# A change to a kernel

A Trainium2 kernel in raw Bass. Each change is traced through the code before it is run; then its result is given, and at the end why.

## The inputs

The reference program's inputs, by name, type and shape:

~~~text
x: float32 [128, 128, 256]
ctx_1024: float32 [128, 128, 256]
L0_attn_W_qkv: float32 [256, 768]
L0_attn_b_qkv: float32 [768]
L0_attn_W_proj: float32 [256, 256]
L0_attn_b_proj: float32 [256]
L0_xattn_Wi_w: float32 [8, 768]
L0_xattn_Wi_b: float32 [8]
L0_xattn_Wf_w: float32 [8, 768]
L0_xattn_Wf_b: float32 [8]
L0_xattn_gn_w: float32 [256]
L0_xattn_gn_b: float32 [256]
L0_ffn_W1: float32 [1024, 256]
L0_ffn_b1: float32 [1024]
L0_ffn_W2: float32 [256, 1024]
L0_ffn_b2: float32 [256]
L0_ffn_scale: float32 []
~~~

## The kernel

This version passes the check below. Parts that the changes do not touch are left out, as marked.

~~~python
from contextlib import ExitStack
import math
import numpy as np
import concourse.bass as bass
from concourse import mybir
F32 = mybir.dt.float32
BF16 = mybir.dt.bfloat16
F32R = mybir.dt.float32r
ACT = mybir.ActivationFunctionType
ALU = mybir.AluOpType
AX_X = mybir.AxisListType.X
P = 128
D = 256
S = 128
G = 4
N = G * S
KD = D // P
DV = D + 4
HID = 1024
H = S // 2
KH = HID // P
# ... lines 22 to 27 left out
SCALE = (D // 16) ** -0.5
# ... lines 29 to 31 left out
ORDER = (0, 2, 4, 6, 1, 3, 5, 7)
# ... lines 33 to 36 left out
class Stage:
# ... lines 38 to 40 left out
    def on(self, it):
        return not isinstance(it, int) or self.first <= it <= self.last
class Counter:
    def __init__(self, handle, stage, per, base):
        self.h, self.stage, self.per, self.base = handle, stage, per, base
    def at(self, it, k):
        if isinstance(it, int) and it < self.stage.first:
            return self.base
        if isinstance(it, int) and it > self.stage.last:
            return self.base + self.stage.steps * self.per
        return it * self.per + (self.base + k - self.stage.first * self.per)
class Chain:
# ... lines 53 to 55 left out
        self.it, self.k = it, 0
    def value(self, k):
        if isinstance(self.it, int):
# ... lines 59 to 70 left out
    def end(self, steps=1):
        assert isinstance(self.it, int) or self.k == self.per, (self.k, self.per)
        self.total += self.k * steps
def build(nc, x, ctx_in, W_qkv, b_qkv, W_proj, b_proj, Wi_w, Wi_b, Wf_w, Wf_b, gn_w, gn_b,
# ... lines 75 to 78 left out
    COMING = Stage(-1, NG - 2)
    SELF = Stage(0, NG - 1)
    CROSS = Stage(1, NG)
    FFN = Stage(2, NG + 1)
    NORMS = Stage(0, NG)
    ctx = ExitStack()
    with ctx:
# ... lines 86 to 90 left out
        def per_step(name, stage, per):
            c = Counter(sem(name), stage, per, 0 if stage is COMING else 1)
            if stage is not COMING:
                opened.append(c)
            return c
        def run(engine, step, chain=None, end=NG - 1):
            for it in range(FIRST_LOOPED):
                step(it)
            with engine.Fori(FIRST_LOOPED, end) as it:
                step(it)
                if chain is not None:
# ... lines 102 to 105 left out
        Awh, Awl = (sb(n, [P, KD, D], F32R) for n in ("Awh", "Awl"))
# ... lines 107 to 115 left out
        b1c = sb("b1c", [P, KH])
# ... lines 117 to 120 left out
        W2f = sb("W2f", [P, KH, D])
# ... lines 122 to 188 left out
        xn1h, xn1l = xn3h, xn3l
        Z = sb("Z", [P, KD, G, 32])
        tok_r = sb("tok_r", [P, S], F32R)
        tok = sb("tok", [P, S], F32R)
        Zo = sb("Zo", [P, KD, 32])
        E = sb("E", [P, 2, P])
        Er = sb("Er", [P, 2, P], F32R)
        Ef = sb("Ef", [P, 2, P], F32R)
        low_t = sb("low_t", [P, 1])
        low_e = sb("low_e", [P, 1])
        T = sb("T", [P, N], F32R)
        Ev = sb("Ev", [P, D])
        gT = sb("gT", [P, N])
        hs_all = sb("hs_all", [P, KH, N])
        ot = sb("ot", [P, G, D])
        stat = sb("stat", [P, 3, G, 6])
        mean, half_gap, ve, lv, rs0, nt, rs = (
            sb(n, [P, 3, G]) for n in ("mean", "half_gap", "ve", "lv", "rs0", "nt", "rs"))
        def bank(name):
            return ctx.enter_context(nc.psum_tensor(name, [P, 512], F32))
        TAB = [bank("TA"), bank("TB")]
        UAB = [bank("UA"), bank("UB")]
        DD = bank("DD")
        QQ = bank("QQ")
# ... lines 213 to 225 stand in the diff
        stage = QKs[:, :, :, :].rearrange("p a b c -> p (a b c)")
        wn = stage[:, 0:1536].rearrange("p (k e) -> p k e", k=KD)
        wT = stage[:, 1536:3072].rearrange("p (w k d) -> p w k d", w=3, k=KD)
        wp = stage[:, 3072:3584].rearrange("p (k o) -> p k o", k=KD)
        bB = stage[:, 3584:4096].rearrange("p (w k n) -> p w k n", w=2, k=KD)
        place = ot[:, 0, :].rearrange("p (t n) -> p t n", t=2)
        bars = ot[:, 1:3, :].rearrange("p a b -> p (a b)")[:, 0:4 * H]
        low = ot[:, 3, 0:P]
        bcol = sb("bcol", [P, 6])
        wgn = Ng[:, 0:2, :].rearrange("p a b -> p (a b)")
        wg3 = xn2T[:, :, :].rearrange("p a b -> p (a b)")[0:16, 0:3 * D]
        bp_b = sc[:, 0:D]
        RAWB = UAB + [PV, GT, DD, QQ] + UAB
        s_load_a = sem("attention_weights_loaded")
        s_load = sem("other_weights_loaded")
        s_gbias = sem("gate_biases_loaded")
        s_ident = sem("ident_made")
        s_zero = sem("zeroed")
        s_idz = sem("ident_step")
        s_set_pe = sem("setup_pe")
        s_set_v = sem("setup_dve")
        s_pre_a = sem("first_log")
        raw_mm = sem("ffn_weights_turned")
        raw_hi = sem("ffn_weights_copied")
        raw_lo = sem("ffn_weights_rest")
# ... lines 251 to 266 left out
        up_mm = per_step("up_mm", FFN, KH)
# ... lines 268 to 285 left out
        sc_ok = per_step("sc_ok", SELF, 1)
        QKs_ok = per_step("QKs_ok", CROSS, 8)
        h_ok = per_step("h_ok", FFN, KH)
# ... lines 289 to 292 left out
        xn1h_ok = per_step("xn1h_ok", COMING, KD)
        xn1l_ok = per_step("xn1l_ok", COMING, KD)
# ... lines 295 to 300 left out
        xf_ok = per_step("xf_ok", FFN, 1)
# ... lines 302 to 322 left out
        x2_ok = per_step("x2_ok", SELF, G)
# ... lines 324 to 326 left out
        ot_ok = per_step("ot_ok", FFN, G)
# ... lines 328 to 346 left out
        def _(sp):
# ... lines 348 to 359 left out
            for c in range(CB):
                load(b1c[64 * (c % 2):64 * (c % 2) + 64, c // 2:KH:2],
# ... lines 362 to 376 left out
            def t_rows(it):
                sp.wait_ge(t_ok.h, t_ok.at(it, 1))
                sp.wait_ge(up_mm.h, up_mm.at(it, 0))
                for b in range(G):
                    sp.dma_start(T[b::8, b * S:(b + 1) * S].bitcast(F32), tok[32 * b:32 * b + 4 * R, :].bitcast(F32))\
# ... lines 382 to 393 left out
            def step(it):
                if SELF.on(it):
                    sp.wait_ge(x2_ok.h, x2_ok.at(it, 0))
# ... lines 397 to 414 left out
                if not isinstance(it, int) or it + 2 < NG:
# ... lines 416 to 418 left out
                if FFN.on(it):
                    sp.wait_ge(ot_ok.h, ot_ok.at(it, G))
# ... lines 421 to 428 left out
        def _(pool):
# ... lines 430 to 488 left out
            pool.memset(T[:, :].bitcast(F32), 0.0)
            pool.memset(gbias[:, :], 0.0).then_inc(s_zero, 1)
            pool.wait_ge(s_set_v, V_BIAS)
            def step(it):
# ... lines 493 to 507 left out
                if CROSS.on(it):
                    pool.wait_ge(y_ok.h, y_ok.at(it, 1))
                    pool.wait_ge(x2_ok.h, x2_ok.at(it, 0))
# ... lines 511 to 523 left out
        def _(act):
            a = a_chain
            def ln_root(which, ready, rooted, it):
                act.wait_ge(ready.h, ready.at(it, 1))
                a.link(act, act.activation(lv[:, which, :], ve[:, which, :], ACT.Ln))
                act.activation(rs0[:, which, :], lv[:, which, :], ACT.Exp, scale=-0.5).then_inc(rooted.h, 1)
            act.preload_act_table_set(EXP_SET)
            act.wait_ge(ve_ok.h, 1)
            act.activation(lv[:, 0, :], ve[:, 0, :], ACT.Ln).then_inc(s_pre_a, 1)
            act.wait_ge(s_pre_a, 1)
            act.activation(rs0[:, 0, :], lv[:, 0, :], ACT.Exp, scale=-0.5).then_inc(rs0_ok.h, 1)
            def evac(it, mm, ok, banks, dst, free):
                for c in range(KD):
                    act.wait_ge(mm.h, mm.at(it, c + 1))
                    if c == 0:
                        for f in free:
                            act.wait_ge(f.h, f.at(it, f.per))
                    act.activation(dst[:, c, :], banks[c][:, :], ACT.Copy).then_inc(ok.h, 1)
            def apply_first(it):
                act.wait_ge(nmr_ok.h, nmr_ok.at(it, 1))
                act.wait_ge(x_loaded.h, x_loaded.at(it, 16))
                act.wait_ge(xn1T_mm.h, xn1T_mm.at(it, 0))
                for b in range(G):
                    ins = act.activation(xn1[:, b, :], xin[:, b, :], ACT.Identity, bias=nmr[:, b:b + 1],
                                         scale=rs[:, 0, b:b + 1])
# ... lines 549 to 554 stand in the diff
            def keep_v(it):
                act.wait_ge(rowterm_ok.h, rowterm_ok.at(it, 1))
                for b in range(G):
                    act.wait_ge(v_mm.h, v_mm.at(it, b + 1))
                    act.activation(V[:, b, :], VB[b][:, 0:DV], ACT.Copy).then_inc(v_ok.h, 1)
            def evac_xn2T(it):
                for c in range(KD):
                    act.wait_ge(xn2T_mm.h, xn2T_mm.at(it, c + 1))
                    if c == 0:
                        act.wait_ge(gate_mm.h, gate_mm.at(it, 0))
                        act.wait_ge(qk_mm.h, qk_mm.at(it, 0))
                    act.activation(xn2T[:, c, :], DB[1 - c][:, :], ACT.Copy).then_inc(xn2T_ok.h, 1)
            def evac_qT(it, m):
                act.wait_ge(qT_mm.h, qT_mm.at(it, m + 1))
                act.wait_ge(score_mm.h, score_mm.at(it, 1))
                act.wait_ge(c_ok.h, c_ok.at(it, 2 * G))
# ... lines 571 to 580 stand in the diff
                    for c in range(KD):
                        act.wait_ge(xn3T_mm.h, xn3T_mm.at(it, c + 1))
                        if c == 0:
                            act.wait_ge(down_mm.h, down_mm.at(it, 0))
                        act.activation(xn3T[:, c, :], (QQ, DD)[c][:, :], ACT.Copy).then_inc(xn3T_ok.h, 1)
                    for c in range(KD):
                        act.activation(xn3h[:, c, :], (QQ, DD)[c][:, :], ACT.Copy).then_inc(xn3h_ok.h, 1)
                if CROSS.on(it):
                    evac_xn2T(it)
                if FFN.on(it):
                    act.wait_ge(x3_ok.h, x3_ok.at(it, 0))
                    act.wait_ge(stored.h, stored.at(it, 0))
                    act.activation(ot[:, :, :], x3[:, :, :], ACT.Copy).then_inc(xf_ok.h, 1)
                if CROSS.on(it):
                    act.wait_ge(gate_ok.h, gate_ok.at(it, 1))
                    a.link(act, act.activation(gabs, gate[:, :], ACT.Abs))
                    a.link(act, act.activation(lsig, gabs, ACT.Exp, scale=-1.0, bias=cut[:, 0:1]))
                    act.activation(gabs, lsig, ACT.Ln, bias=1.0).then_inc(lnsig_ok.h, 1)
                if COMING.on(it):
                    ln_root(0, ve_ok, rs0_ok, it)
                if SELF.on(it):
                    act.wait_ge(score_mm.h, score_mm.at(it, 1))
                    act.wait_ge(rowterm_ok.h, rowterm_ok.at(it, 1))
                    for b in range(G):
                        ins = act.activation(sc[:, b * S:(b + 1) * S], TAB[0][:, b * S:(b + 1) * S], ACT.Identity,
                                             bias=rowterm[:, b:b + 1], scale=SCALE)
                    ins.then_inc(sc_ok.h, 1)
                if isinstance(it, int) and it == 0:
                    for i in range(4):
                        act.wait_ge(raw_mm, i + 1)
                        hi, _ = w1_parts(i)
                        act.activation(hi, w1_turned(i), ACT.Copy).then_inc(raw_hi, 1)
                if FFN.on(it):
                    act.preload_act_table(ACT.Gelu)
                def keep_qk(t):
                    act.wait_ge(qk_mm.h, qk_mm.at(it, t + 1))
                    if t == 0:
                        act.wait_ge(c_ok.h, c_ok.at(it, 0))
                    for r in (3, 1, 0, 2):
                        act.activation(QKs[:, 2 * t:2 * t + 2, r::4, :],
                                       QKB[r][:, :].rearrange("p (b f i) -> p b f i", b=2, f=2), ACT.Copy)\
                            .then_inc(QKs_ok.h, 1)
                for i, hc in enumerate(ORDER):
                    if i == 4 and CROSS.on(it):
                        keep_qk(0)
# ... lines 626 to 632 stand in the diff
                def dexp(b, hf):
                    act.wait_ge(d_mm.h, d_mm.at(it, 2 * b + hf + 1))
                    act.wait_ge(c_ok.h, c_ok.at(it, max(2 * b + hf - 1, 0)))
                    act.activation(dx[hf], DB[hf][:, :], ACT.Exp)\
                        .then_inc(dexp_ok.h, 1)
                def hs(b):
                    act.wait_ge(pv_mm.h, pv_mm.at(it, b + 1))
                    act.wait_ge(ht_mm.h, ht_mm.at(it, max(b - 1, 0)))
                    act.activation(HS[:, b % 2, :], PB[b % 2][:, 0:D], ACT.Copy).then_inc(HS_ok.h, 1)
                def ht(b):
                    act.wait_ge(ht_mm.h, ht_mm.at(it, b + 1))
                    if b >= 2:
                        act.wait_ge(ng_ok.h, ng_ok.at(it, b - 1))
                        act.wait_ge(hred_ok.h, hred_ok.at(it, b - 1))
                    act.activation(HT[:, b % 2, :, :].rearrange("p k n -> p (k n)"), PB[b % 2][:, 0:2 * (P + 4)], ACT.Copy).then_inc(HT_ok.h, 1)
                    act.wait_ge(HT_ok.h, HT_ok.at(it, b + 1))
                    act.wait_ge(hred_ok.h, hred_ok.at(it, b))
                    act.activation(sq[:, :].rearrange("p (k n) -> p k n", k=2), HT[:, b % 2, :, 0:P], ACT.Square).then_inc(sq_ok.h, 1)
                def exps():
                    act.wait_ge(y_ok.h, y_ok.at(it, 1))
                    for b in range(G):
                        ins = act.activation(y[:, b * S:(b + 1) * S], y[:, b * S:(b + 1) * S], ACT.Exp,
                                             bias=nmx[:, b:b + 1], accum_out=psums[:, b:b + 1])
                    ins.then_inc(probs_ok.h, 1)
                def PT_copy():
                    act.wait_ge(PT_mm.h, PT_mm.at(it, 1))
                    act.activation(PT[:, :], TAB[1][:, :], ACT.Copy).then_inc(PT_ok.h, 1)
                cross, own, coming = CROSS.on(it), SELF.on(it), COMING.on(it)
                if cross:
                    act.wait_ge(md_ok.h, md_ok.at(it, 1))
                    act.activation(em[0:32, :], em[0:32, :], ACT.Exp, scale=-1.0, bias=lntau[0:32, :])\
                        .then_inc(em_ok.h, 1)
                    dexp(0, 0)
                    dexp(0, 1)
                if own:
                    exps()
                if cross:
                    dexp(1, 0)
                    hs(0)
                    dexp(1, 1)
                    ht(0)
                if own:
                    PT_copy()
                if cross:
                    dexp(2, 0)
                    hs(1)
# ... lines 679 to 684 stand in the diff
                        act.activation(W2f[:, 2 * i:2 * i + 2, :],
# ... lines 686 to 705 stand in the diff
                    ln_root(slice(1 if own else 2, 3 if cross else 2), norms_ve_ok, norms_rs0_ok, it)
                if coming:
                    evac_qT(it, 1)
                if isinstance(it, int):
                    a.end()
            run(act, step, a)
        @block.vector
        def _(dve):
            v = v_chain
            setup = [0]
            def done(ins):
                setup[0] += 1
                ins.then_inc(s_set_v, 1)
                dve.wait_ge(s_set_v, setup[0])
            def ln_stats(i, X):
                for b in range(G):
                    ins = dve.bn_stats(stat[:, i, b, :], X[:, b, :])
                return ins
            def ln_moments(which, ready, link):
                even, odd = stat[:, which, :, 0:3], stat[:, which, :, 3:6]
                m, gap, e = mean[:, which, :], half_gap[:, which, :], ve[:, which, :]
                dve.tensor_tensor(m, even[..., 1], odd[..., 1], ALU.add)
# ... lines 728 to 754 left out
            def xn1_low(it):
                dve.wait_ge(up_mm.h, up_mm.at(it, KH))
                for c in range(KD):
                    dve.wait_ge(xn1h_ok.h, xn1h_ok.at(it, c + 1))
                    dve.tensor_tensor(xn1l[:, c, :], xn1T[:, c, :], xn1h[:, c, :].bitcast(F32), ALU.subtract)\
                       .then_inc(xn1l_ok.h, 1)
# ... lines 761 to 765 left out
            for w in range(3):
                n += 1
                dve.wait_ge(s_set_pe, n)
                done(dve.tensor_copy(wT[:, w, :, :].rearrange("p k d -> p (k d)"), TAB[w % 2][:, :]))
            for k in range(KD):
                n += 1
                dve.wait_ge(s_set_pe, n)
                done(dve.tensor_copy(Awh[:, k, :], UAB[k][:, 0:D]))
                done(dve.tensor_tensor(Awl[:, k, :], UAB[k][:, 0:D], Awh[:, k, :].bitcast(F32), ALU.subtract))
            for k in range(KD):
                n += 1
                dve.wait_ge(s_set_pe, n)
                done(dve.tensor_copy(Wvh[:, k, 0:D], UAB[k][:, 0:D]))
                done(dve.tensor_tensor(Wvl[:, k, 0:D], UAB[k][:, 0:D], Wvh[:, k, 0:D].bitcast(F32), ALU.subtract))
# ... lines 780 to 782 left out
            done(dve.tensor_scalar(wcol[:, :], QQ[:, KD + 1:2 * KD + 1], SCALE, None, ALU.mult))
# ... lines 784 to 786 left out
            done(dve.tensor_tensor(cvp[:, :], DD[:, D:2 * D], bp_b, ALU.add))
            done(dve.tensor_copy(cq[:, :], QQ[:, 0:KD]))
            done(dve.tensor_scalar(c0[:, :], QQ[:, KD:KD + 1], SCALE, None, ALU.mult))
# ... lines 790 to 796 left out
            done(dve.tensor_copy(WgT[:, :, 0:16], PV[:, 0:64].rearrange("p (k n) -> p k n", k=4)))
# ... lines 798 to 809 left out
            both = GT[:, :].rearrange("p (t c) -> p t c", t=2)
# ... lines 811 to 824 left out
            def step(it):
                coming, own, cross, ffn = COMING.on(it), SELF.on(it), CROSS.on(it), FFN.on(it)
                v.start(it)
                link = lambda ins: v.link(dve, ins)
                if ffn:
# ... lines 830 to 843 left out
                if ffn:
                    dve.wait_ge(gram_mm.h, gram_mm.at(it, 1))
                    dve.wait_ge(t_loaded.h, t_loaded.at(it, 0))
                    link(dve.tensor_copy(tok_r[:, :], GT[:, 0:S]))
                    dve.scalar_tensor_tensor(tok[:, :], tok_r[:, :].bitcast(F32), low_t[:, 0:1], GT[:, 0:S],
# ... lines 849 to 851 left out
                if ffn:
# ... lines 853 to 855 left out
                    dve.scalar_tensor_tensor(Ef[:, :, :], Er[:, :, :].bitcast(F32), low_e[:, 0:1], E[:, :, :],
                                             ALU.mult, ALU.add).then_inc(e_ok.h, 1)
                if coming:
                    dve.wait_ge(x_loaded.h, x_loaded.at(it, 16))
                    stats = ln_stats(0, xin)
                if cross:
                    dve.wait_ge(gate_mm.h, gate_mm.at(it, 1))
                    dve.tensor_scalar(gate[:, :], GT[:, 0:P], gbias[:, 0:1], None, ALU.add).then_inc(gate_ok.h, 1)
                if coming:
# ... lines 865 to 871 left out
                if cross:
                    dve.wait_ge(sel_mm.h, sel_mm.at(it, 1))
                    link(dve.tensor_copy(acs[:, 0:2, :].rearrange("p a n -> p (a n)"), DD[0:32, 0:2 * P]))
                    dve.tensor_tensor_scan(acs[:, 2, :], acs[:, 1, :], DD[0:32, P:2 * P], -3e38,
# ... lines 876 to 896 left out
                if coming:
# ... lines 898 to 901 left out
                if own:
                    dve.wait_ge(sc_ok.h, sc_ok.at(it, 1))
# ... lines 904 to 916 left out
                if isinstance(it, int) and it == 0:
                    for i in range(4):
                        dve.wait_ge(raw_hi, i + 1)
                        hi, lo = w1_parts(i)
                        dve.tensor_tensor(lo, w1_turned(i), hi.bitcast(F32), ALU.subtract).then_inc(raw_lo, 1)
# ... lines 922 to 927 left out
                def o_out(b):
# ... lines 929 to 931 left out
                    dve.tensor_tensor(ot[:, b, :], OB[b][:, 0:D], ot[:, b, :], ALU.add).then_inc(ot_ok.h, 1)
                def gT_copy():
                    dve.wait_ge(gT_mm.h, gT_mm.at(it, 1))
                    dve.wait_ge(adapt_mm.h, adapt_mm.at(it, 0))
                    dve.scalar_tensor_tensor(gT[:, :].rearrange("p (b s) -> p b s", b=G),
                                             GT[:, :].rearrange("p (b s) -> p b s", b=G), bias_row[:, 0:1],
# ... lines 938 to 960 left out
                def add_x2(b):
# ... lines 962 to 965 left out
                    dve.scalar_tensor_tensor(x2[:, b, :], XB[b][:, (b % 2) * D:(b % 2) * D + D],
                                             rinv[:, b:b + 1], xb[:, b, :], ALU.mult, ALU.add).then_inc(x2_ok.h, 1)
# ... lines 968 to 975 left out
                if ffn:
# ... lines 977 to 980 left out
                if cross:
                    dve.wait_ge(em_mm.h, em_mm.at(it, 1))
                    dve.tensor_copy(emT[:, :], GT[:, 0:32]).then_inc(emT_ok.h, 1)
# ... lines 984 to 986 left out
                if ffn:
# ... lines 988 to 996 left out
                if own:
                    for b in range(G):
                        add_x2(b)
                    dve.wait_ge(x2_ok.h, x2_ok.at(it, G))
# ... lines 1001 to 1010 left out
                if ffn:
# ... lines 1012 to 1022 left out
                if coming:
# ... lines 1024 to 1037 left out
                    ln_scale(norms, link)
                if cross:
                    dve.wait_ge(xn3T_mm.h, xn3T_mm.at(it, 2))
                    dve.wait_ge(e_loaded.h, e_loaded.at(it, 0))
                    dve.wait_ge(ev_loaded.h, ev_loaded.at(it, R * G * 16))
                    ln_apply(2, x3, xn3)
                if own:
                    dve.wait_ge(xn2T_mm.h, xn2T_mm.at(it, 2))
                    ln_apply(1, x2, xn2)
                if ffn:
                    o_out(2)
                    o_out(3)
                if isinstance(it, int):
                    v.end()
            run(dve, step, v)
        @block.tensor
        def _(pe):
            def transposes(it, src, banks, mm, waits, chunks=range(KD)):
                for w, k in waits:
                    pe.wait_ge(w.h, w.at(it, k))
                for c in chunks:
                    for b in range(G):
# ... lines 1060 to 1069 stand in the diff
                for b in range(G):
                    for w in (Wvh, Wvl):
# ... lines 1072 to 1092 stand in the diff
            for w in range(3):
                if w == 2:
                    pe.wait_ge(s_set_v, V_WT)
                for ec in range(KD):
                    for kd in range(KD):
                        ins = pe.transpose(TAB[w % 2][:, ec * D + kd * P:ec * D + kd * P + P],
                                           wn[:, kd, w * D + ec * P:w * D + ec * P + P], ident[:, :])
                ins.then_inc(s_set_pe, 1)
            pe.wait_ge(s_set_v, V_WT + 2)
            for k in range(KD):
                for ec in range(KD):
                    ins = pe.matmul(UAB[k][:, 0:D], wT[:, 0, ec, k * P:(k + 1) * P], wT[:, 1, ec, :],
                                    start=(ec == 0), stop=(ec == 1))
                ins.then_inc(s_set_pe, 1)
            turn_xn1(-1, TAB)
            for k in range(KD):
                pe.wait_ge(s_set_v, V_WT + 4 + 2 * k)
                for ec in range(KD):
                    ins = pe.matmul(UAB[k][:, 0:D], wT[:, 2, ec, k * P:(k + 1) * P], wp[:, ec, :],
                                    start=(ec == 0), stop=(ec == 1))
                ins.then_inc(s_set_pe, 1)
            for m in range(KD):
                for ec in range(KD):
                    pe.matmul(QQ[:, KD + 1 + m:KD + 2 + m], wT[:, 0, ec, m * P:(m + 1) * P],
                              bcol[:, 2 + ec:3 + ec], start=(ec == 0), stop=(ec == 1))
            for ec in range(KD):
                pe.matmul(DD[:, D:2 * D], bB[:, 1, ec, :], wp[:, ec, :], start=(ec == 0), stop=(ec == 1))
            for m in range(KD):
                for ec in range(KD):
                    pe.matmul(QQ[:, m:m + 1], wT[:, 1, ec, m * P:(m + 1) * P], bcol[:, ec:ec + 1],
                              start=(ec == 0), stop=(ec == 1))
            for ec in range(KD):
                ins = pe.matmul(QQ[:, KD:KD + 1], bB[:, 0, ec, :], bcol[:, ec:ec + 1], start=(ec == 0), stop=(ec == 1))
            ins.then_inc(s_set_pe, 1)
            for k in range(4):
                src = wg3[0:16, k * P:(k + 1) * P] if k < 2 else wgn[0:16, (k - 2) * P:(k - 1) * P]
                ins = pe.transpose(PV[:, 16 * k:16 * k + 16], src, ident[0:16, 0:16])
            ins.then_inc(s_set_pe, 1)
            pe.wait_ge(s_zero, 1)
            for t in range(2):
# ... lines 1133 to 1141 stand in the diff
                for i in range(4):
                    for q in range(4):
                        for c in range(2):
                            ins = pe.matmul(RAWB[i][U * c:U * c + U, q * P:(q + 1) * P],
                                            w1n[i % 2][:, q, 2 * (i // 2) + c::CB], ident[:, :],
                                            start=True, stop=True)
                    ins.then_inc(raw_mm, 1)
# ... lines 1149 to 1154 stand in the diff
                            ins = pe.matmul(RAWB[4 + i][U * c:U * c + U, kk * D + oc * P:kk * D + oc * P + P],
                                            w2n[oc][:, i * D + 2 * kk + c:(i + 1) * D:CB], ident[:, :],
                                            start=True, stop=True)
                ins.then_inc(raw_mm, 1)
            def step(it):
                coming, own, cross, ffn = COMING.on(it), SELF.on(it), CROSS.on(it), FFN.on(it)
                pe.wait_ge(emT_ok.h, emT_ok.at(it, 0))
                pe.wait_ge(gT_ok.h, gT_ok.at(it, 0))
                pe.wait_ge(ctxT_ok.h, ctxT_ok.at(it, 0))
                pe.wait_ge(qT_ok.h, qT_ok.at(it, 0))
                def gates():
                    pe.wait_ge(xn2T_ok.h, xn2T_ok.at(it, 2))
                    pe.wait_ge(t_ok.h, t_ok.at(it, 1))
                    for k in range(4):
                        src = xn2T if k < 2 else ctxT
                        for b in range(G):
                            ins = pe.matmul(GT[32 * b:32 * b + 32, 0:S], WgT[:, k, :], src[:, k % 2, b * S:(b + 1) * S],
                                            start=(k == 0), stop=(k == 3))
                    ins.then_inc(gate_mm.h, 1)
                def sums():
                    pe.wait_ge(csum_ok.h, csum_ok.at(it, 1))
                    pe.matmul(DD[0:32, P:2 * P], sel_i[:, :], csum[:, :], start=True, stop=True)
                    pe.matmul(DD[0:32, 0:P], sel_f[:, :], csum[:, :], start=True, stop=True).then_inc(sel_mm.h, 1)
                def score(b):
                    for k in range(KD):
                        ins = pe.matmul(TAB[0][:, b * S:(b + 1) * S], qT[:, k, b * S:(b + 1) * S],
                                        xn1T[:, k, b * S:(b + 1) * S], start=(k == 0), stop=(k == 1))
                    return ins
                if ffn:
                    transposes(it, xn3, [QQ, DD], xn3T_mm, [(xn_ok[2], 0), (dexp_ok, 0)])
                if own:
                    for b in range(G):
                        ins = score(b)
                    ins.then_inc(score_mm.h, 1)
                if isinstance(it, int) and it == 0:
                    turn_w1()
                    turn_w2(0)
                    turn_w2(1)
                if ffn:
                    pe.wait_ge(z_ok.h, z_ok.at(it, 1))
                    pe.wait_ge(ot_ok.h, ot_ok.at(it, 0))
                    for k in range(KD):
                        for b in range(G):
                            ins = pe.matmul(GT[32 * b:32 * b + 32, 0:S], Z[:, k, b, :],
                                            xn3T[:, k, b * S:(b + 1) * S], start=(k == 0), stop=(k == 1))
                    ins.then_inc(gram_mm.h, 1)
                def up(i):
                    hc = ORDER[i]
                    if i == 0:
                        pe.wait_ge(ot_ok.h, ot_ok.at(it, 0))
# ... lines 1205 to 1228 stand in the diff
                        pe.wait_ge(gate_ok.h, gate_ok.at(it, 1))
                    else:
                        pe.wait_ge(QKs_ok.h, QKs_ok.at(it, 4))
                    for b in range(2):
                        tok = slice((2 * t + b) * S, (2 * t + b + 1) * S)
                        for f in range(2):
                            for r in range(4):
                                lane = slice(32 * r, 32 * r + 32)
                                ins = pe.matmul(QKB[r][:, (2 * b + f) * P:(2 * b + f + 1) * P],
                                                ctxT[lane, f, tok], xn2T[lane, f, tok], start=True, stop=True)
                    ins.then_inc(qk_mm.h, 1)
                if cross:
                    turn_xn2(it)
                for i in range(4):
                    if ffn:
                        up(i)
                    if i == 0 and cross:
                        gates()
                if ffn:
                    up_adapter(0)
                if cross:
                    sums()
                for i in range(4, KH):
                    if ffn:
                        up(i)
                    if cross and i in (4, 6):
                        qk(i // 2 - 2)
                if ffn:
                    up_adapter(1)
                def down(b, part=range(KH)):
                    if part[0] == 0 and b == 0:
                        pe.wait_ge(QKs_ok.h, QKs_ok.at(it, 7))
# ... lines 1261 to 1267 stand in the diff
                            pe.wait_ge(h_ok.h, h_ok.at(it, i + 1))
                        elif b == 1 and i == 0:
                            pe.wait_ge(h_ok.h, h_ok.at(it, 5))
                        ins = pe.matmul(OB[b][:, 0:D], hs_all[:, k, b * S:(b + 1) * S], W2f[:, k, :],
                                        start=(i == 0), stop=(i == KH - 1))
                    if part[-1] == KH - 1:
                        ins.then_inc(down_mm.h, 1)
                def low_rank():
                    pe.wait_ge(zo_ok.h, zo_ok.at(it, 1))
                    pe.wait_ge(QKs_ok.h, QKs_ok.at(it, 8))
                    pe.wait_ge(h_ok.h, h_ok.at(it, KH))
                    for k in range(KD):
                        for c in range(CB):
                            ins = pe.matmul(GT[32 * c:32 * c + 32, :], Zo[:, k, :], hs_all[:, KD * c + k, :],
                                            start=(k == 0), stop=(k == 1))
                    ins.then_inc(gT_mm.h, 1)
                def adapt(b):
                    if b == 0:
                        pe.wait_ge(gT_ok.h, gT_ok.at(it, 1))
                        pe.wait_ge(ev_loaded.h, ev_loaded.at(it, R * G * 16))
                    pe.matmul(OB[b][:, 0:D], gT[:, b * S:(b + 1) * S], Ev[:, :], start=False, stop=True,
                              skip_group_check=True).then_inc(adapt_mm.h, 1)
# ... lines 1290 to 1300 left out
                def pv(b):
# ... lines 1302 to 1305 left out
                    elif b == 1:
                        pe.wait_ge(h_ok.h, h_ok.at(it, 6))
# ... lines 1308 to 1311 left out
                                        C[:, b % 2, h, :], start=True, stop=True)
                    ins.then_inc(pv_mm.h, 1)
                def turn_h(b):
                    pe.wait_ge(HS_ok.h, HS_ok.at(it, b + 1))
                    for k in range(2):
                        ins = pe.matmul(PB[b % 2][:, k * (P + 4):(k + 1) * (P + 4)], HS[:, b % 2, k * P:(k + 1) * P],
                                        centre[:, :], start=True, stop=True)
                    ins.then_inc(ht_mm.h, 1)
                def turn_em():
                    pe.wait_ge(em_ok.h, em_ok.at(it, 1))
                    pe.wait_ge(QKs_ok.h, QKs_ok.at(it, 8))
                    pe.wait_ge(gT_ok.h, gT_ok.at(it, 1))
                    pe.transpose(GT[:, 0:P], em[:, :], ident[:, :]).then_inc(em_mm.h, 1)
                def turn_probs():
                    pe.wait_ge(probs_ok.h, probs_ok.at(it, 1))
                    for b in range(G):
                        ins = pe.transpose(TAB[1][:, b * S:(b + 1) * S], y[:, b * S:(b + 1) * S], ident[:, :])
                    ins.then_inc(PT_mm.h, 1)
                def attend(b):
                    if b == 0:
                        pe.wait_ge(PT_ok.h, PT_ok.at(it, 1))
# ... lines 1333 to 1338 stand in the diff
                        ins.then_inc(px_mm.h, 1)
                if cross:
                    decay(0, 0)
                    decay(0, 1)
                if ffn:
                    down(0)
                    low_rank()
                if cross:
                    decay(1, 0)
                    pv(0)
                    decay(1, 1)
                    turn_em()
                if own:
                    turn_probs()
                if cross:
                    turn_h(0)
                    decay(2, 0)
                if ffn:
                    adapt(0)
                if cross:
                    pv(1)
                    decay(2, 1)
                if own:
                    attend(0)
                    attend(1)
                if cross:
                    turn_h(1)
                    decay(3, 0)
                if ffn:
                    down(1, range(0, 4))
                if cross:
                    pv(2)
                    decay(3, 1)
                if own:
                    attend(2)
                    attend(3)
                if cross:
                    turn_h(2)
                if ffn:
                    down(1, range(4, KH))
# ... lines 1379 to 1384 stand in the diff
                    pe.wait_ge(raw_hi, 8)
                    pe.wait_ge(raw_lo, 4)
# ... lines 1387 to 1401 stand in the diff
            run(pe, step)
LOADS_A = 6
LOADS = 2 * KD + CB + 3
V_WT = 7 + 2 + 1
V_BIAS = V_WT + 2 + 4 + 4 + 6
SETUP_V = V_BIAS + 2 + 1 + 2 + 1 + 8 + 1 + 3 + 5 + 2
def kernel(**inputs):
    import concourse.bacc as bacc
    from concourse.bass_utils import run_bass_kernel_spmd
    nc = bacc.Bacc("TRN2", target_bir_lowering=False, num_devices=1)
    names = ["x", "ctx_1024", "L0_attn_W_qkv", "L0_attn_b_qkv", "L0_attn_W_proj", "L0_attn_b_proj",
             "L0_xattn_Wi_w", "L0_xattn_Wi_b", "L0_xattn_Wf_w", "L0_xattn_Wf_b", "L0_xattn_gn_w",
             "L0_xattn_gn_b", "L0_ffn_W1", "L0_ffn_b1", "L0_ffn_W2", "L0_ffn_b2", "L0_ffn_scale"]
    arrays, args = {}, []
    for name in names:
        a = np.ascontiguousarray(inputs[name])
        if a.ndim == 0:
            a = a.reshape(1)
        arrays[name] = a
        args.append(nc.dram_tensor(name, a.shape, mybir.dt.from_np(a.dtype), kind="ExternalInput").ap())
    out = nc.dram_tensor("out", arrays["x"].shape, F32, kind="ExternalOutput").ap()
# ... lines 1423 to 1425 left out
~~~

## The check

Each version is built for the chip and then run in the instruction-level simulator with its race detector on. The run must end, and the outputs must be finite and agree with the reference within bounds. A version can fail by a data race, a semaphore race, a deadlock, NaN or inf, wrong values, a read of memory that it has not written, or a refusal by the build. The simulator fills memory that was never written with NaN and refuses most reads of bytes that still belong to an earlier tile. The race detector takes semaphore waits and drains, with what follows from them, as order. Queue order serves between TensorE's matmuls and transposes, except in the row-tile case below; on another engine it does not order a compute instruction's write after an earlier compute instruction's read, whatever the distance. It also counts as data races, when nothing orders them, two engines on one PSUM bank and 32-partition quadrant, reads included; two matmuls from different row tiles of one tiling mode into one bank and quadrant; and two Pool instructions in which different Q7 cores both read or both write the same 16 partitions, the cores being counted from each operand's start partition. A wait on an engine's compute instruction covers its earlier compute instructions. Most reads of SBUF or PSUM bytes last written under another tensor's name are refused, padding included.

## Change 1, to the kernel above

~~~diff
--- before.py
+++ after.py
@@ -213,13 +213,13 @@
         PV = bank("PV")
         GT = bank("GT")
         gabs, lsig = GT[:, P:2 * P], GT[:, 2 * P:3 * P]
-        UP = UAB + [PV, TAB[1]]
-        QKB = [TAB[0], QQ, GT, DD]
+        UP = UAB + [PV, TAB[1], TAB[0], UAB[1], PV, TAB[1]]
+        QKB = [UAB[0], QQ, GT, DD]
         DB = [DD, QQ]
         PB = [PV, UAB[1]]
-        OB = [TAB[0], UAB[0], GT, UAB[0]]
+        OB = [UAB[0], TAB[0], GT, UAB[0]]
         VB = [QQ, DD, UAB[1], PV]
-        XB = [TAB[1], TAB[1], TAB[0], TAB[0]]
+        XB = [TAB[1], TAB[1], UAB[0], UAB[0]]
         raw = hs_all[:, :, :].rearrange("p a b -> p (a b)")
         w1n = [raw[:, 1024 * i:1024 * i + 1024].rearrange("p (q d) -> p q d", q=4) for i in range(2)]
         w2n = [raw[:, 2048 + 1024 * i:3072 + 1024 * i] for i in range(2)]
@@ -549,6 +549,7 @@
                 ins.then_inc(xn_ok[0].h, 1)
             def evac_xn1T(it, banks):
                 evac(it, xn1T_mm, xn1T_ok, banks, xn1T, [score_mm])
+            def evac_xn1h(it, banks):
                 act.wait_ge(up_mm.h, up_mm.at(it, KH))
                 for c in range(KD):
                     act.activation(xn1h[:, c, :], banks[c][:, :], ACT.Copy).then_inc(xn1h_ok.h, 1)
@@ -571,10 +572,11 @@
                 act.activation(qT[:, m, :], TAB[m][:, :], ACT.Identity, bias=cq[:, m:m + 1]).then_inc(qT_ok.h, 1)
             apply_first(-1)
             evac_xn1T(-1, TAB)
+            evac_xn1h(-1, TAB)
             act.wait_ge(s_set_v, V_BIAS)
+            keep_v(-1)
             evac_qT(-1, 0)
             evac_qT(-1, 1)
-            keep_v(-1)
             def step(it):
                 a.start(it)
                 if FFN.on(it):
@@ -626,7 +628,7 @@
                         keep_qk(1)
                     if FFN.on(it):
                         act.wait_ge(up_mm.h, up_mm.at(it, i + 1))
-                        act.activation(hs_all[:, hc, :], UP[i % 4][:, :], ACT.Gelu, bias=b1c[:, hc:hc + 1])\
+                        act.activation(hs_all[:, hc, :], UP[i][:, :], ACT.Gelu, bias=b1c[:, hc:hc + 1])\
                             .then_inc(h_ok.h, 1)
                 if FFN.on(it) and CROSS.on(it):
                     act.preload_act_table_set(EXP_SET)
@@ -679,6 +681,12 @@
                     dexp(2, 1)
                 if cross:
                     ht(1)
+                if cross:
+                    dexp(3, 0)
+                    hs(2)
+                    dexp(3, 1)
+                if coming:
+                    apply_first(it)
                 if isinstance(it, int) and it == 0:
                     for i in range(4):
                         act.wait_ge(raw_mm, 5 + i)
@@ -686,20 +694,17 @@
                                        RAWB[4 + i][:, :].rearrange("p (k o) -> p k o", k=2), ACT.Copy)\
                             .then_inc(raw_hi, 1)
                 if cross:
-                    dexp(3, 0)
-                    hs(2)
-                    dexp(3, 1)
-                if coming:
-                    apply_first(it)
-                if cross:
                     ht(2)
                     hs(3)
                     ht(3)
+                if coming:
+                    evac_xn1T(it, (QQ, DD))
+                if cross:
                     act.wait_ge(harg_ok.h, harg_ok.at(it, 1))
                     a.link(act, act.activation(htmp[:, :], harg[:, :], ACT.Ln))
                     act.activation(hrs0[:, :], htmp[:, :], ACT.Exp, scale=-0.5).then_inc(hrs0_ok.h, 1)
                 if coming:
-                    evac_xn1T(it, (QQ, DD))
+                    evac_xn1h(it, (QQ, DD))
                     keep_v(it)
                     evac_qT(it, 0)
                 if own or cross:
@@ -1060,10 +1065,12 @@
                         ins = pe.transpose(banks[c][:, b * S:(b + 1) * S], src[:, b, c * P:(c + 1) * P], ident[:, :])
                     ins.then_inc(mm.h, 1)
             def turn_xn1(it, banks):
+                if isinstance(it, int) and it == 0:
+                    pe.wait_ge(raw_hi, 6)
                 transposes(it, xn1, banks, xn1T_mm, [(xn_ok[0], 1), (dexp_ok, 2 * G)])
             def turn_xn2(it):
                 transposes(it, xn2, [QQ, DD], xn2T_mm, [(xn_ok[1], 0), (xn3h_ok, 2)])
-            def project_v(it):
+            def project(it):
                 pe.wait_ge(xn1h_ok.h, xn1h_ok.at(it, KD))
                 pe.wait_ge(dexp_ok.h, dexp_ok.at(it, 2 * G))
                 pe.wait_ge(HT_ok.h, HT_ok.at(it, G))
@@ -1072,21 +1079,23 @@
                         for k in range(KD):
                             pe.matmul(VB[b][:, 0:DV], xn1h[:, k, b * S:(b + 1) * S], w[:, k, :],
                                       start=(w is Wvh and k == 0), stop=False)
+                pe.wait_ge(x2_ok.h, x2_ok.at(it, 2))
+                pe.wait_ge(ot_ok.h, ot_ok.at(it, 2))
+                for m in range(KD):
+                    for w in (Awh, Awl):
+                        for k in range(KD):
+                            pe.matmul(TAB[m][:, :], w[:, k, m * P:(m + 1) * P], xn1h[:, k, :],
+                                      start=(w is Awh and k == 0), stop=False)
                 pe.wait_ge(xn1l_ok.h, xn1l_ok.at(it, KD))
                 for b in range(G):
                     for k in range(KD):
                         ins = pe.matmul(VB[b][:, 0:DV], xn1l[:, k, b * S:(b + 1) * S], Wvh[:, k, :],
                                         start=False, stop=(k == 1))
                     ins.then_inc(v_mm.h, 1)
-            def project_q(it):
-                pe.wait_ge(x2_ok.h, x2_ok.at(it, G))
-                pe.wait_ge(xn1h_ok.h, xn1h_ok.at(it, KD))
-                pe.wait_ge(xn1l_ok.h, xn1l_ok.at(it, KD))
                 for m in range(KD):
-                    for w, xt in ((Awh, xn1h), (Awl, xn1h), (Awh, xn1l)):
-                        for k in range(KD):
-                            ins = pe.matmul(TAB[m][:, :], w[:, k, m * P:(m + 1) * P], xt[:, k, :],
-                                            start=(w is Awh and xt is xn1h and k == 0), stop=(xt is xn1l and k == 1))
+                    for k in range(KD):
+                        ins = pe.matmul(TAB[m][:, :], Awh[:, k, m * P:(m + 1) * P], xn1l[:, k, :],
+                                        start=False, stop=(k == 1))
                     ins.then_inc(qT_mm.h, 1)
             pe.wait_ge(s_ident, 1)
             pe.wait_ge(s_load_a, 16 * LOADS_A)
@@ -1133,9 +1142,8 @@
                 ins = pe.matmul(GT[:, 4 * H * t:4 * H * (t + 1)], place[:, t, :], bars[:, :], start=True, stop=True)
             ins.then_inc(s_set_pe, 1)
             pe.wait_ge(s_set_v, V_WT + 6)
-            project_q(-1)
             pe.wait_ge(s_set_v, SETUP_V)
-            project_v(-1)
+            project(-1)
             def turn_w1():
                 pe.wait_ge(s_load, 16 * LOADS)
                 pe.wait_ge(v_ok.h, v_ok.at(-1, G))
@@ -1149,6 +1157,7 @@
             def turn_w2(i):
                 if i >= 2:
                     pe.wait_ge(raw_lo, i - 1)
+                    pe.wait_ge(x2_ok.h, x2_ok.at(0, G))
                 for kk in range(2):
                     for oc in range(KD):
                         for c in range(2):
@@ -1205,24 +1214,26 @@
                         pe.wait_ge(xn3h_ok.h, xn3h_ok.at(it, 2))
                     elif i == 1:
                         pe.wait_ge(HT_ok.h, HT_ok.at(it, 0))
-                    elif i >= 4:
+                    elif i == 4:
+                        pe.wait_ge(sc_ok.h, sc_ok.at(it, 1))
+                    elif i >= 5:
                         pe.wait_ge(h_ok.h, h_ok.at(it, i - 3))
                     for w, xt in ((W1h, xn3h), (W1l, xn3h), (W1h, xn3l)):
                         for k in range(KD):
                             if i == 0 and xt is xn3l:
                                 pe.wait_ge(xn3l_ok.h, xn3l_ok.at(it, k + 1))
-                            pe.matmul(UP[i % 4][:, :], w[:, k, hc * P:(hc + 1) * P], xt[:, k, :],
+                            pe.matmul(UP[i][:, :], w[:, k, hc * P:(hc + 1) * P], xt[:, k, :],
                                       start=(w is W1h and xt is xn3h and k == 0), stop=False)
                 def up_adapter(j):
                     if j == 0:
                         pe.wait_ge(t_loaded.h, t_loaded.at(it, G * 16))
                         pe.wait_ge(e_ok.h, e_ok.at(it, 1))
                     for r in range(R):
-                        pe.matmul(UP[r][:, :], Ef[32 * r:32 * r + 32, j, :], T[32 * r:32 * r + 32, :],
+                        pe.matmul(UP[4 * j + r][:, :], Ef[32 * r:32 * r + 32, j, :], T[32 * r:32 * r + 32, :],
                                   start=False, stop=True).then_inc(up_mm.h, 1)
                 def qk(t):
                     if t == 0:
-                        pe.wait_ge(sc_ok.h, sc_ok.at(it, 1))
+                        pe.wait_ge(h_ok.h, h_ok.at(it, 1))
                         pe.wait_ge(xn3h_ok.h, xn3h_ok.at(it, 2))
                         pe.wait_ge(t_ok.h, t_ok.at(it, 1))
                         pe.wait_ge(acs_ok.h, acs_ok.at(it, 1))
@@ -1261,7 +1272,8 @@
                     elif part[0] == 0 and b == 2:
                         pe.wait_ge(emT_ok.h, emT_ok.at(it, 1))
                     elif part[0] == 0 and b == 3:
-                        pe.wait_ge(ot_ok.h, ot_ok.at(it, 2))
+                        pe.wait_ge(ot_ok.h, ot_ok.at(it, 1))
+                        pe.wait_ge(x2_ok.h, x2_ok.at(it, G))
                     for i in part:
                         k = ORDER[i]
                         if b == 0 and i >= 4:
@@ -1333,6 +1345,8 @@
                         pe.wait_ge(v_ok.h, v_ok.at(it, 0))
                     elif b == 2:
                         pe.wait_ge(ot_ok.h, ot_ok.at(it, 1))
+                        if isinstance(it, int) and it == 0:
+                            pe.wait_ge(raw_lo, 1)
                     ins = pe.matmul(XB[b][:, (b % 2) * D:(b % 2) * D + D], PT[:, b * S:(b + 1) * S], V[:, b, 0:D],
                                     start=True, stop=True)
                     if b % 2 == 1:
@@ -1379,6 +1393,8 @@
                     adapt(1)
                 if cross:
                     pv(3)
+                if coming:
+                    turn_xn1(it, (QQ, DD))
                 if isinstance(it, int) and it == 0:
                     turn_w2(2)
                     turn_w2(3)
@@ -1387,15 +1403,10 @@
                 if cross:
                     turn_h(3)
                 if ffn:
-                    down(2, range(0, 4))
-                if coming:
-                    turn_xn1(it, (QQ, DD))
-                if ffn:
-                    down(2, range(4, KH))
+                    down(2)
                     adapt(2)
                 if coming:
-                    project_v(it)
-                    project_q(it)
+                    project(it)
                 if ffn:
                     down(3)
                     adapt(3)
~~~

### Trace

1. The diff, hunk by hunk.
 - Bank lists. `UP` has eight entries: UA, UB, PV, TB, TA, UB, PV, TB. `QKB[0]` goes from TA to UA, `OB` becomes UA, TA, GT, UA, and `XB[2:4]` goes from TA to UA.
 - `evac_xn1h` is split from `evac_xn1T`. In setup, `keep_v(-1)` now precedes the `evac_qT` calls.
 - Gelu reads `UP[i]`.
 - In the ACT step, `dexp(3,*)`, `hs(2)` and `apply_first` move ahead of the W2f copies. `evac_xn1T` moves ahead of the `harg` Ln.
 - `turn_xn1` waits `raw_hi` 6 at step 0. `project_v` and `project_q` merge into `project`, with `x2_ok` 2 and `ot_ok` 2.
 - `turn_w2(2)` and `turn_w2(3)` wait x2_ok(0, G).
 - `up(4)` waits `sc_ok`, `qk(0)` waits `h_ok` 1, `up_adapter` writes `UP[4*j+r]`.
 - `down(3)` waits `ot_ok` 1 and `x2_ok` G. `attend(2)` adds `raw_lo` 1 at step 0.
 - `turn_xn1` moves behind `pv(3)`, and `down(2)` is whole.

2. Up projection, middle trip. PE writes UA, UB, PV and TB for i=0..3, then adapter 0 closes them. `up(4)` writes TA. Its last contents are the scores, read by ACT before `sc_ok`, and `sc_ok.at(it, 1)` closes that. At it=NG there are no scores. TA was last read by the previous `o_out(1)`, which `ot_ok.at(it, 0)` in `up(0)` covers. i=5,6,7 go to UB, PV, TB with `h_ok` 2,3,4, the Gelus of i=1,2,3, so the banks match.

3. Does `sc_ok` before `up(4)` make a cycle? ACT needs `gate_ok`, `rowterm_ok` and the scores. Gates, `sums()` and adapter 0 are issued before `up(4)`. The old `qk(0)` also waited `sc_ok` before adapter 1 could run, so the new wait adds only independence from the i=4 matmuls, which increment nothing. `rowterm_ok`'s producer is left out, but it cannot depend on `qk_mm`, since `qk(0)` previously stood behind `sc_ok`. No cycle is visible.

4. `qk(0)` into UA: `h_ok` 1 covers the Gelu of i=0. At it=1 there is no FFN, so `h_ok.at(1,1)` is the base. UA then holds either `XB` data of step 0 or the turned W2. PE waited `raw_hi` 8 and, in `turn_w2(2)`, x2_ok(0, G). From step 1 to 2, `turn_xn2` waits `xn_ok[1]`, whose `ln_apply(1, ...)` stands behind `add_x2` on DVE. Both are ordered.

5. Row tiles. `up_adapter(1)` sends r=0..3 to TA, UB, PV, TB, four distinct banks. `qk` sends r=0..3 to UA, QQ, GT, DD, also distinct. Adapter 0's row tile 0 write to UA is finished before `qk` via `h_ok` 1.

6. `down(0)` into UA: keep_qk order is (3,1,0,2), so the last UA read is the third of the second four, `QKs_ok` 7, which is the wait present. At NG+1 the Gelu of i=0 is covered, since `up(7)` waited `h_ok` 4. `down(1)` into TA waits `h_ok` 5, exactly the Gelu of `UP[4]`.

7. Accumulation groups left open. UA between `down(0)` and `adapt(0)`: pv goes to PV, the h transpose to PV, probabilities to TB. TA between the halves of `down(1)`: attend(2), attend(3) write UA, pv(2) PV. `adapt(1)` thus adds to intact bits. In `project`, VB uses QQ, DD, UB, PV and the q groups TA, TB. Each bank holds one group with one start at its first matmul. The PSUM page of the Trainium skill says a first-flag clears only its own bank, so the interleaving does not erase a partial sum.

8. `attend(2)` into UA waits `ot_ok` 1, the read of `OB[0]`. At it=1, `turn_em` already waited `QKs_ok` 8. At it=0, `raw_lo` 1 covers DVE's read of `RAWB[0]`, and DVE reads it after `raw_hi` 1. `down(3)` into UA needs `OB[0]` read (`ot_ok` 1) and both `XB` halves (`x2_ok` G); both are waited.

9. `project` into TAB: TB was `XB[0:2]`, closed by `x2_ok` 2; TA was `OB[1]`, closed by `ot_ok` 2. Without FFN (it=0,1), TA's score read precedes ACT's `probs_ok`, which `turn_probs` waited. UB and PV: `HT_ok` G, and at step 0 `raw_hi` 8. QQ and DD: `xn1h_ok` KD follows all reads by `evac_xn1T` and `evac_xn1h` on ACT.

10. Can `ot_ok` 2 hang? `adapt(1)` precedes `project` on PE. The place of `o_out(1)` on DVE is left out. Only if it stood behind the norms' `ln_scale`, which needs ACT past `evac_qT(it, 0)`, would a cycle form. `o_out(2)` and `o_out(3)` are printed at the end; an earlier FFN block exists after `add_x2`. This stays unproved but the printed lines show no cycle. `xn1_low` needs only `xn1h_ok` and `up_mm`, so standing behind it does no harm.

11. Step 0 order. ACT: PT_copy, `apply_first`, W2f copies. PE: attend, `turn_xn1` (waits `xn_ok[0]` and `raw_hi` 6), `turn_w2(2)`. ACT's first two copies need `raw_mm` 5,6, issued early; the third needs `turn_w2(2)`, behind `turn_xn1`, which by then can run. QQ and DD (`RAWB[5]`, `RAWB[4]`) are free after `raw_hi` 6. `x2_ok` G needs DVE's adds, fed by finished attends. It drains.

12. General moved `turn_xn1`: `dexp_ok` 2G is met by ACT before `apply_first`. `turn_h(3)` needs `hs(3)`, behind `ht(2)`, whose `turn_h(2)` is earlier on PE. `ht(3)` needs `turn_h(3)`, behind `turn_xn1`, which needs the earlier `apply_first`. No loop. Between `turn_xn1` and `project`, PE writes UA, UB, PV, GT only, so QQ and DD keep the turned data for both evacuations. xn1T's old readers: `score_mm` covers PE; DVE's prior `xn1_low` precedes the q projection and hence this score. xn1h over xn3h still waits `up_mm` KH.

13. Setup: `project(-1)` waits SETUP_V before any write; ACT holds at `keep_v(-1)`, then qT. PE issues v's final matmuls before q's, the same order. Whether DVE's omitted setup needs `qT_ok` cannot be seen; no printed line asks it. Next-step reuse of UB and PV is covered: `qT_ok` at step start follows `keep_v` on ACT.

14. Weighing: no fault is found. The riskiest new accesses are `project` overwriting TA, closed by `pe.wait_ge(ot_ok.h, ot_ok.at(it, 2))`, and UA reuse, closed by `x2_ok` G in `down(3)`. The residual risk is a hang from the hidden place of `o_out(1)`. The forecast is that the version should pass.

Verdict before the run: it passes the check (chance of passing: 82 in 100).

### Result

The version passed the check. It also gave the right result on a Trainium2 chip.

## Why change 1 passed

A near version failed with a data race:

~~~text
PsumBankConflict: PSUM bank conflict (core 0): PE WRITE(UA) and the earlier DVE READ(UA) both use PSUM bank 2, partitions 0-31, and nothing orders them: the earlier instruction is DVE instruction #3866 and engine PE is only synchronized with DVE instructions through #3865.
Prior Instruction I-2757 : DVE TensorTensor wait:S[xf_ok]>=33 out=[dt.float32@ot_set:[[1024, 128], [1, 256]]] in=[dt.float32@UA_set:[[512, 128], [1, 256]], dt.float32@ot_set:[[1024, 128], [1, 256]]] op=AluOpType.add  update:S[ot_ok]++1
[cut]
~~~

From that version to this one:

~~~diff
--- before.py
+++ after.py
@@ -1273,4 +1273,5 @@
                         pe.wait_ge(emT_ok.h, emT_ok.at(it, 1))
                     elif part[0] == 0 and b == 3:
+                        pe.wait_ge(ot_ok.h, ot_ok.at(it, 1))
                         pe.wait_ge(x2_ok.h, x2_ok.at(it, G))
                     for i in part:
~~~

The weakest place is the reuse of UA inside one step. The change makes `OB = [UAB[0], TAB[0], GT, UAB[0]]`, so `down(3)` overwrites the bank from which DVE reads block 0 in `dve.tensor_tensor(ot[:, b, :], OB[b][:, 0:D], ot[:, b, :], ALU.add)`.

`pe.wait_ge(ot_ok.h, ot_ok.at(it, 1))` in `down(3)` orders that read. The near version had only `x2_ok` G there. Its message names the pair: PE write of UA against the DVE add that reads UA, with PE synchronized only through #3865 and the read at #3866.

That read waits `xf_ok`>=33. `Counter.at` for `FFN` gives `xf_ok.at(it, 1)` = it, so the step is 33. `attend(2)` waits `ot_ok` 1 when `own`, and `project` waits `ot_ok` 2 when `coming`; either would have covered it. Step 33 is therefore past `SELF`. There `x2_ok.at(it, G)` returns only its final value and says nothing about this step's `o_out(0)`.

In the kernel before the change block 0 was in TA. UA held blocks 1 and 3, and `down(3)` waited `ot_ok` 2.

The deciding rule, two engines on one bank and quadrant without order, stands in the message; the PSUM page of the Trainium skill calls it a hardware error too when the two access them at the same time.

The trace in hindsight. The forecast was right. Step 8 decided it: `down(3)` "needs `OB[0]` read (`ot_ok` 1) and both `XB` halves". It did not ask which wait still works once `own` and `coming` are off.

Step 14 is false in "UA reuse, closed by `x2_ok` G in `down(3)`": the near version kept that wait and raced; `ot_ok` 1 closes the read of `OB[0]`.

Step 12 is false in "PE writes UA, UB, PV, GT only": PV is not written between `turn_xn1` and `project`. Those writes are `turn_h(3)` to UB, `down(2)` and `adapt(2)` to GT and, at step 0, W2 to UA and UB. QQ and DD stay safe.

Steps 3, 10 and 13 rested on left-out DVE lines (`rowterm_ok`, `o_out(1)`, setup); the pass settles their hang doubts.

To carry over. When PSUM banks are reassigned in a software pipeline, check each reuse also in the last steps, where waits of finished stages return only their final value: there the order after a read made in that same step must come from something that still runs in that step, such as a wait on the reader's own counter.
